# Graph message-passing block: gathered edge filters, scatter-add, residual and normalization

A Trainium2 kernel in raw Bass, and a series of changes to it. Each change is traced through the code, then its result is given.

The kernel handles 50000 edges as 98 groups of up to 512, spread over 128 partitions with `R = 4` edges each. In the first phase GpSimd gathers node rows into `xg`, the tensor engine transposes them and forms filters and messages from float32r high and low parts, and the scalar and vector engines evaluate the softplus and split each operand. Edges of a group that share a source are summed through `same`; GpSimd then scatter-adds the `sums` slots into `acc`, which the sync engine has filled with the output bias less `LOG2`. A second phase reads `acc` back, applies softplus and `Wo2`, adds twice the input and normalizes each row. The tensor, scalar and vector engines run their stages through `run(...)`, where a lag shifts a stage to later steps, and counting semaphores order the buffers between engines.

## The inputs

The reference program's inputs, by name, type and shape:

~~~text
x: float32 [50000, 256]
src: int32 [50000]
dst: int32 [50000]
edge_attr_64: float32 [50000, 64]
edge_weight1: float32 [50000, 1]
L0_gnn_W_in2f: float32 [256, 256]
L0_gnn_Wf1: float32 [64, 256]
L0_gnn_bf1: float32 [256]
L0_gnn_Wf2: float32 [256, 256]
L0_gnn_bf2: float32 [256]
L0_gnn_Wo1: float32 [256, 256]
L0_gnn_bo1: float32 [256]
L0_gnn_Wo2: float32 [256, 256]
L0_gnn_bo2: float32 [256]
~~~

## The kernel

This version passes the check below.

~~~python
from contextlib import ExitStack
import concourse.bass as bass
from concourse import mybir
ALU = mybir.AluOpType
ACT = mybir.ActivationFunctionType
F32 = mybir.dt.float32
F32R = mybir.dt.float32r
I32 = mybir.dt.int32
P = 128
R = 4
RING = 12
XRING = 11
ARING = 2
SRING = 2
AHEAD = 23
EARLY_CLEARS = 8
FIRST_CLEARS = 36
CLEARS_A_STEP = 16
LOG2 = 0.6931471805599453
LN_MAX = 40.0
EPS = 1e-5
class Group:
    def __init__(self, number, parity, nth, rows):
        self.n, self.par, self.nth, self.rows = number, parity, nth, rows
        self.p = rows // R
        self.slot = number % RING
        self.xs = number % XRING
        self.xnth = number // XRING + 1
        self.last = number - RING
def wait(eng, sem, value):
    if isinstance(value, int) and value <= 0:
        return
    eng.wait_ge(sem, value)
def build(nc, t, out):
    N, D = t["x"].shape
    E = N
    G, A = t["edge_attr_64"].shape[:2]
    H = D // P
    ROWS = R * P
    assert D == 2 * P and 2 * A == P and G == -(-E // ROWS) and E % R == 0
    TAIL = E - (G - 1) * ROWS
    def group(n):
        return Group(n, n % 2, n // 2 + 1, ROWS if n < G - 1 else TAIL)
    def run(*stages, before={}):
        for s in range(G + max(lag for _, lag in stages)):
            if s in before:
                before[s]()
            for stage, lag in stages:
                if 0 <= s - lag < G:
                    stage(group(s - lag))
    acc = nc.dram_tensor("acc", [N + R * P, D], F32, kind="Internal").ap()
    with ExitStack() as ctx:
        def sb(name, shape, dt=F32):
            return ctx.enter_context(nc.sbuf_tensor(name, shape, dt))
        def sem(name):
            return ctx.enter_context(nc.semaphore(name))
        pair = [ctx.enter_context(nc.psum_tensor(f"pair{i}", [P, 2, 512], F32)) for i in range(4)]
        bank = [pair[i // 2][:, i % 2] for i in range(8)]
        ident = sb("ident", [P, P])
        later = sb("later", [P, R, P])
        ones_r = sb("ones_r", [P, P], F32R)
        sums = sb("sums", [P, RING, R, D])
        w_in, wf2, wo1 = (sums[:, k // 2, k % 2 * H:(k % 2 + 1) * H] for k in range(3))
        w_in_h, w_in_l, wf2_h, wf2_l, wo1_h, wo1_l = (
            sb(n, [P, H, D], F32R) for n in ("w_in_h", "w_in_l", "wf2_h", "wf2_l", "wo1_h", "wo1_l"))
        wo2_h, wo2_l = w_in_h, w_in_l
        bo1, bo2, wf1, bo2_l = (sums[:, RING - 1, k] for k in range(4))
        bo2_h, ones = sums[:, RING - 2, 0].bitcast(F32R), sums[:, RING - 2, 1, 0:P]
        bo2_l = bo2_l.bitcast(F32R)
        wf1_h = sb("wf1_h", [P, D], F32R)
        wf1_hl = sb("wf1_hl", [P, D], F32R)
        bf1, bf2 = (sb(n, [P, H]) for n in ("bf1", "bf2"))
        neg_bf1 = sb("neg_bf1", [P, H])
        bf1_two = sb("bf1_two", [P, H, 2])
        bias_w = sb("bias_w", [P, H])
        bo2_hl = sb("bo2_hl", [P, D], F32R)
        src_i = sums[:, 2, 0:2].rearrange("p k d -> p (k d)")[:, 0:R * G].bitcast(I32).rearrange("p (r g) -> p r g", r=R)
        src_t, wgt_t = (sb(n, [P, R, G]) for n in ("src_t", "wgt_t"))
        dst_t = sb("dst_t", [P, R, G], I32)
        spare_i = sb("spare_i", [P, 1], I32)
        spare_f = sb("spare_f", [P, R])
        to_spare = sb("to_spare", [P, R, G])
        half = sb("half", [P, 1])
        neg_half = sb("neg_half", [P, R])
        CLEAR = 2
        fill = sb("fill", [P, CLEAR, D])
        attr = sb("attr", [P, ARING, ROWS])
        srcb = sb("srcb", [P, SRING, ROWS], I32)
        xg = sb("xg", [P, XRING, R, D])
        src_ix = [sb(f"src_ix{k}", [P, R], I32) for k in range(RING)]
        x_h, x_l = (sb(n, [P, 2, H, R, P], F32R) for n in ("x_h", "x_l"))
        a_h, a_l = (sb(n, [P, R, P], F32R) for n in ("a_h", "a_l"))
        zs, ssp = (sb(n, [P, H, 512]) for n in ("zs", "ssp"))
        ssp_h, ssp_l = (sb(n, [P, 2, H, R, P], F32R) for n in ("ssp_h", "ssp_l"))
        FROM = [0, 4, 7, 9]
        same = sb("same", [P, 2, R * (R + 1) // 2, P], F32R)
        alike = sb("alike", [P, 2, R])
        move = sb("move", [P, R])
        h_sb, msg = (sb(n, [P, H, 512]) for n in ("h_sb", "msg"))
        msg_h, msg_l = (sb(n, [P, H, R, P], F32R) for n in ("msg_h", "msg_l"))
        m_h, m_l = (sb(n, [P, R, D], F32R) for n in ("m_h", "m_l"))
        MRING, DEPTH, NRING = 4, 3, 4
        m_in = sums[:, 0:MRING]
        res = sums[:, MRING:MRING + DEPTH]
        normed = sums[:, MRING + DEPTH:MRING + DEPTH + NRING]
        x_in = xg
        grown = [zs, h_sb]
        ssp2, ssp2_h, ssp2_l = [ssp, msg], ssp_h, ssp_l
        wo2 = attr[:, G % ARING].rearrange("p (h d) -> p h d", h=H)
        squares = srcb[:].rearrange("p u c -> p (u c)").bitcast(F32).rearrange("p (r d) -> p r d", d=D)
        total, neg_mean, square, veps, rstd = (sb(n, [P, DEPTH, R]) for n in ("total", "neg_mean", "square", "veps", "rstd"))
        dve_own = sem("dve_own")
        dst_in, src_in, wgt_in, tab_made = sem("dst_in"), sem("src_in"), sem("wgt_in"), sem("tab_made")
        bo1_in, fill_made, cleared = sem("bo1_in"), sem("fill_made"), sem("cleared")
        made = sem("made")
        bo2_zero, bo2_in = sem("bo2_zero"), sem("bo2_in")
        wf1_in, w_in_in, b_in, wf2_in, wo1_in, wo2_in = (sem(n) for n in ("wf1_in", "w_in_in", "b_in", "wf2_in", "wo1_in", "wo2_in"))
        w_in_cast, wf2_cast, wo1_cast, wo2_cast = (sem(n) for n in ("w_in_cast", "wf2_cast", "wo1_cast", "wo2_cast"))
        wf1_made, w_in_made, wf2_made, wo1_made, wo2_made = (sem(n) for n in ("wf1_made", "w_in_made", "wf2_made", "wo1_made", "wo2_made"))
        two_made, bias_ps, bias_made = sem("two_made"), sem("bias_ps"), sem("bias_made")
        attr_in = [sem(f"attr_in{u}") for u in range(ARING)]
        srcb_in = [sem(f"srcb_in{u}") for u in range(SRING)]
        xg_in = [sem(f"xg_in{u}") for u in range(XRING)]
        added = sem("added")
        src_ready = sem("src_ready")
        same_ready = sem("same_ready")
        move_ready = sem("move_ready")
        xt_ps = sem("xt_ps")
        xh_sb, xl_sb = sem("xh_sb"), sem("xl_sb")
        ah_sb, al_sb = sem("ah_sb"), sem("al_sb")
        z_ps = sem("z_ps")
        abs_sb, exp_sb, ln_sb, ssp_sb, ssph_sb, sspl_sb = (
            sem(n) for n in ("abs_sb", "exp_sb", "ln_sb", "ssp_sb", "ssph_sb", "sspl_sb"))
        h_ps, w_ps = sem("h_ps"), sem("w_ps")
        h_kept = sem("h_kept")
        msg_sb = sem("msg_sb")
        msgh_sb, msgl_sb = sem("msgh_sb"), sem("msgl_sb")
        m_ps = sem("m_ps")
        mh_sb, ml_sb = sem("mh_sb"), sem("ml_sb")
        y_ps, y_sb = sem("y_ps"), sem("y_sb")
        pool_step = sem("pool_step")
        m_got = [sem(f"m_got{u}") for u in range(MRING)]
        x_got = [sem(f"x_got{u}") for u in range(XRING)]
        mt_ps = sem("mt_ps")
        exp2, ln2, ssp2_sb, ssp2h_sb, ssp2l_sb = (sem(n) for n in ("exp2", "ln2", "ssp2_sb", "ssp2h_sb", "ssp2l_sb"))
        o_ps = sem("o_ps")
        res_sb, mean_sb = sem("res_sb"), sem("mean_sb")
        square_sb, square_dve = sem("square_sb"), sem("square_dve")
        veps_sb = sem("veps_sb")
        rstd_sb, norm_sb = sem("rstd_sb"), sem("norm_sb")
        stored = [sem(f"stored{u}") for u in range(NRING)]
        block = ctx.enter_context(nc.Block())
        CLEARS = N // P // CLEAR
        TABLES = 1 + R
        assert N // P % CLEAR == 0
        CLEAR_REST = len(range(CLEARS * CLEAR * P, N + R * P, CLEAR * P))
        def rows_of(ap, g):
            return ap[bass.ds(g.n * ROWS, g.rows)]
        def xg_count(g):
            return sum(16 * R for n in range(g.xs, g.n + 1, XRING))
        def col(table, r, g):
            return table[0:g.p, r, bass.ds(g.n, 1)]
        @block.sync
        def _(sp):
            def load_attr(n):
                g, u = group(n), n % ARING
                wait(sp, al_sb, n - ARING + 1)
                for k in range(2):
                    sp.dma_start(attr[k * A:(k + 1) * A, u], t["edge_attr_64"][n]).then_inc(attr_in[u], 16)
            def load_src(n):
                g, u = group(n), n % SRING
                wait(sp, same_ready, (n - SRING + 1) * R)
                sp.dma_start(srcb[:, u], t["src_rows"][n].partition_broadcast(P)).then_inc(srcb_in[u], 16)
            sp.dma_start(dst_t[:].rearrange("p r g -> p (r g)"), t["dst"].rearrange("p r g -> p (r g)")).then_inc(dst_in, 16)
            load_attr(0)
            sp.dma_start(bo1, t["L0_gnn_bo1"].partition_broadcast(P)).then_inc(bo1_in, 16)
            sp.dma_start(src_i.rearrange("p r g -> p (r g)"), t["src"].rearrange("p r g -> p (r g)")).then_inc(src_in, 16)
            sp.dma_start(wgt_t[:].rearrange("p r g -> p (r g)"), t["edge_weight1"].rearrange("p r g -> p (r g)")).then_inc(wgt_in, 16)
            load_attr(1)
            load_src(0)
            sp.wait_ge(fill_made, 1)
            clears = 0
            def clear_to(count):
                nonlocal clears
                for c in range(clears, min(count, CLEARS)):
                    sp.dma_start(acc[c * CLEAR * P:(c + 1) * CLEAR * P, :].rearrange("(p k) d -> p (k d)", k=CLEAR), fill[:, 0:CLEAR].rearrange("p k d -> p (k d)")).then_inc(cleared, 16)
                clears = max(clears, min(count, CLEARS))
            clear_to(EARLY_CLEARS)
            sp.wait_ge(xg_in[0], 16 * R)
            clear_to(FIRST_CLEARS)
            for a in range(CLEARS * CLEAR * P, N + R * P, CLEAR * P):
                b = min(a + CLEAR * P, N + R * P)
                sp.dma_start(acc[a:b, :].rearrange("(p k) d -> p (k d)", k=CLEAR), fill[0:(b - a) // CLEAR].rearrange("p k d -> p (k d)")).then_inc(cleared, 16)
            for n in range(2, G + 1):
                if n < G:
                    load_attr(n)
                load_src(n - 1)
                clear_to(FIRST_CLEARS + (n - 1) * CLEARS_A_STEP)
            assert clears == CLEARS
            wait(sp, al_sb, G - ARING + 1)
            sp.dma_start(wo2, t["L0_gnn_Wo2"]).then_inc(wo2_in, 16)
            def fetch_m(g):
                if g.n == 0:
                    sp.wait_ge(added, 16 * R * G)
                wait(sp, mt_ps, (g.n - MRING + 1) * H)
                sp.dma_start(m_in[0:g.p, g.n % MRING].rearrange("p r d -> p (r d)"), rows_of(acc, g).rearrange("(p r) d -> p (r d)", r=R)).then_inc(m_got[g.n % MRING], 16)
            def fetch_x(g):
                if g.n < XRING:
                    sp.wait_ge(xt_ps, 2 * max(n + 1 for n in range(G) if n % XRING == g.xs))
                wait(sp, res_sb, g.n - XRING + 1)
                sp.dma_start(x_in[0:g.p, g.xs].rearrange("p r d -> p (r d)"), rows_of(t["x"], g).rearrange("(p r) d -> p (r d)", r=R)).then_inc(x_got[g.xs], 16)
            def store(g):
                u = g.n % NRING
                sp.wait_ge(norm_sb, g.n + 1)
                sp.dma_start(rows_of(out, g).rearrange("(p r) d -> p (r d)", r=R), normed[0:g.p, u].rearrange("p r d -> p (r d)")).then_inc(stored[u], 16)
            for n in range(G - XRING, G):
                fetch_x(group(n % XRING))
            for s in range(G + 8):
                if s < G:
                    fetch_m(group(s))
                if 8 <= s:
                    store(group(s - 8))
                if XRING <= s - 1 < G:
                    fetch_x(group(s - 1))
            for u in range(NRING):
                sp.wait_ge(stored[u], 16 * len(range(u, G, NRING)))
        @block.gpsimd
        def _(pool):
            pool.memset(ident[:], 0.0).then_inc(pool_step, 1)
            pool.memset(later[:], 1.0).then_inc(pool_step, 1)
            pool.memset(neg_half[:], -0.5).then_inc(made, 1)
            pool.memset(half[:], 0.5).then_inc(made, 1)
            pool.memset(ones, 1.0).then_inc(made, 1)
            pool.memset(bo2, 0.0).then_inc(bo2_zero, 1)
            pool.iota(spare_i[:], [[0, 1]], base=N, channel_multiplier=1).then_inc(made, 1)
            pool.wait_ge(pool_step, 2)
            pool.affine_select(out=ident[:], in_=ident[:], compare_op=ALU.not_equal, fill=1.0, base=0,
                               pattern=[[-1, P]], channel_multiplier=1).then_inc(made, 1)
            pool.affine_select(out=later[:, 0], in_=later[:, 0], compare_op=ALU.is_ge, fill=0.0, base=0,
                               pattern=[[1, P]], channel_multiplier=-1).then_inc(made, 1)
            def gather(r):
                def stage(g):
                    if g.n == 0 and r == 0:
                        pool.wait_ge(dst_in, 16)
                    if r == 0:
                        wait(pool, xt_ps, (g.n - XRING + 1) * 2)
                    pool.indirect_dma_start(xg[0:g.p, g.xs, r], None, t["x"],
                                            bass.IndirectOffsetOnAxis(ap=dst_t[0:g.p, r, g.n:g.n + 1], axis=0)).then_inc(xg_in[g.xs], 16)
                return stage
            def scatter(r):
                def stage(g):
                    if r == 0:
                        if g.n == 0:
                            pool.wait_ge(cleared, 16 * (CLEARS + CLEAR_REST))
                        pool.wait_ge(src_ready, g.n + 1)
                        wait(pool, added, g.n * R * 16)
                    if r % 2 == 0:
                        pool.wait_ge(y_sb, g.n * 2 + r // 2 + 1)
                    pool.indirect_dma_start(acc, bass.IndirectOffsetOnAxis(ap=src_ix[g.slot][0:g.p, r:r + 1], axis=0),
                                            sums[0:g.p, g.slot, r], None, compute_op=ALU.add).then_inc(added, 16)
                return stage
            gathered = 0
            def gather_to(count):
                nonlocal gathered
                while gathered < min(count, G * R):
                    gather(gathered % R)(group(gathered // R))
                    gathered += 1
            gather_to(AHEAD * R)
            for n in range(G):
                for r in range(R):
                    scatter(r)(group(n))
                gather_to(AHEAD * R + (n + 1) * (G - AHEAD) * R // (G - 4))
            def norm(g):
                u = g.n % DEPTH
                pool.wait_ge(square_sb, g.n + 1)
                pool.wait_ge(square_dve, g.n + 1)
                pool.tensor_scalar(veps[0:g.p, u], square[0:g.p, u], 1.0 / D, EPS, ALU.mult, ALU.add).then_inc(veps_sb, 1)
                pool.wait_ge(veps_sb, g.n + 1)
                pool.tensor_tensor(rstd[0:g.p, u], veps[0:g.p, u], neg_half[0:g.p], ALU.pow).then_inc(rstd_sb, 1)
                pool.wait_ge(rstd_sb, g.n + 1)
                wait(pool, stored[g.n % NRING], g.n // NRING * 16)
                for r in range(R):
                    last = pool.tensor_scalar(normed[0:g.p, g.n % NRING, r], res[0:g.p, u, r], neg_mean[0:g.p, u, r:r + 1],
                                              rstd[0:g.p, u, r:r + 1], ALU.add, ALU.mult)
                last.then_inc(norm_sb, 1)
            run((norm, 0))
        @block.tensor
        def _(pe):
            pe.wait_ge(made, 6)
            def filter_bias():
                pe.wait_ge(two_made, 2)
                pe.wait_ge(wf2_in, 16)
                for m in range(H):
                    for k in range(H):
                        last = pe.matmul(bank[5][:, 2 * m:2 * m + 2], wf2[:, k, m * P:(m + 1) * P], bf1_two[:, k], start=k == 0, stop=k == H - 1)
                last.then_inc(bias_ps, 1)
            def three(o, stat_h, stat_l, mov_h, mov_l):
                terms = [ab for sh, sl, mh, ml in zip(stat_h, stat_l, mov_h, mov_l) for ab in ((sh, mh), (sh, ml), (sl, mh))]
                for n, (a, b) in enumerate(terms):
                    last = pe.matmul(o, a, b, start=n == 0, stop=n == len(terms) - 1)
                return last
            def turn_x(q):
                def stage(g):
                    pe.wait_ge(xg_in[g.xs], xg_count(g))
                    wait(pe, xl_sb, (g.n - 1) * 2 + q + 1)
                    for h in range(H):
                        for k in range(2):
                            c = (h * 2 + k) * P
                            last = pe.transpose(bank[q][:, c:c + g.p], xg[0:g.p, g.xs, 2 * q + k, h * P:(h + 1) * P], ident[0:g.p, 0:g.p])
                    last.then_inc(xt_ps, 1)
                return stage
            def filter1(g):
                if g.n == 0:
                    pe.wait_ge(wf1_made, 1)
                pe.wait_ge(al_sb, g.n + 1)
                wait(pe, ssp_sb, g.n * H)
                for h in range(H):
                    o = bank[2 + h][:].rearrange("m (r e) -> m r e", r=R)[:, :, 0:g.p]
                    pe.matmul(o, wf1_hl[:, h * P:(h + 1) * P], a_h[:, :, 0:g.p], start=True, stop=False)
                    last = pe.matmul(o, wf1_hl[:, h * P:(h + 1) * P], a_l[:, :, 0:g.p], start=False, stop=True)
                last.then_inc(z_ps, 1)
            def transposed(m, psum, w_h, w_l, in_h, in_l):
                cols = slice(m * P, (m + 1) * P)
                return three(psum, [w_h[:, k, cols] for k in range(H)], [w_l[:, k, cols] for k in range(H)], in_h, in_l)
            def h_of(m):
                def stage(g):
                    if g.n == 0:
                        pe.wait_ge(w_in_made, 1)
                    if m == 0:
                        pe.wait_ge(xl_sb, g.n * 2 + 2)
                    wait(pe, h_kept, g.n * H + m)
                    transposed(m, bank[4][:].rearrange("f (r e) -> f r e", r=R)[:, :, 0:g.p], w_in_h, w_in_l,
                               [x_h[:, g.par, k, :, 0:g.p] for k in range(H)], [x_l[:, g.par, k, :, 0:g.p] for k in range(H)]).then_inc(h_ps, 1)
                return stage
            def w_of(m):
                def stage(g):
                    if g.n == 0:
                        pe.wait_ge(wf2_made, 1)
                        pe.wait_ge(bias_made, 1)
                    if m == 0:
                        pe.wait_ge(sspl_sb, g.n * H + H)
                    wait(pe, msg_sb, g.n * H + m)
                    transposed(m, bank[5][:].rearrange("f (r e) -> f r e", r=R)[:, :, 0:g.p], wf2_h, wf2_l,
                               [ssp_h[:, g.par, k, :, 0:g.p] for k in range(H)], [ssp_l[:, g.par, k, :, 0:g.p] for k in range(H)]).then_inc(w_ps, 1)
                return stage
            def out1(q):
                def stage(g):
                    if g.n == 0:
                        pe.wait_ge(wo1_made, 1)
                    if q == 0:
                        pe.wait_ge(msgl_sb, g.n * H + H)
                    wait(pe, ml_sb, g.n * R + 2 * q)
                    for k in range(2):
                        last = three(bank[6][0:g.p, k * D:(k + 1) * D],
                                     [msg_h[:, h, 2 * q + k, 0:g.p] for h in range(H)], [msg_l[:, h, 2 * q + k, 0:g.p] for h in range(H)],
                                     [wo1_h[:, h] for h in range(H)], [wo1_l[:, h] for h in range(H)])
                    last.then_inc(m_ps, 1)
                return stage
            def summed(q):
                def stage(g):
                    pe.wait_ge(ml_sb, g.n * R + 2 * q + 2)
                    if q == 0:
                        pe.wait_ge(same_ready, g.n * R + R)
                    wait(pe, y_sb, g.n * 2 + q)
                    for k in range(2):
                        b = 2 * q + k
                        o = bank[7][0:g.p, k * D:(k + 1) * D]
                        for a in range(b + 1):
                            for m in (m_h, m_l):
                                last = pe.matmul(o, same[0:g.p, g.par, FROM[a] + b - a, 0:g.p], m[0:g.p, a],
                                                 start=a == 0 and m is m_h, stop=a == b and m is m_l)
                    last.then_inc(y_ps, 1)
                return stage
            run((w_of(1), 2), (summed(0), 3), (h_of(0), 1), (summed(1), 3), (filter1, 0), (turn_x(0), 0),
                (out1(0), 2), (turn_x(1), 0), (w_of(0), 1), (h_of(1), 1), (out1(1), 2), before={1: filter_bias})
            def turn2(h):
                def stage(g):
                    pe.wait_ge(m_got[g.n % MRING], (g.n // MRING + 1) * 16)
                    wait(pe, ssp2_sb, g.n - 1)
                    for r in range(R):
                        last = pe.transpose(pair[g.par][:, h, r * P:r * P + g.p], m_in[0:g.p, g.n % MRING, r, h * P:(h + 1) * P], ident[0:g.p, 0:g.p])
                    last.then_inc(mt_ps, 1)
                return stage
            def out2(q):
                def stage(g):
                    if g.n == 0:
                        pe.wait_ge(wo2_made, 3)
                    pe.wait_ge(ssp2l_sb, g.n + 1)
                    wait(pe, res_sb, g.n - 1)
                    for k in range(2):
                        r = 2 * q + k
                        o = pair[2 + g.par][0:g.p, q, k * D:(k + 1) * D]
                        pe.matmul(o, ones_r[:, 0:g.p], bo2_hl[:], start=True, stop=False)
                        for h in range(H):
                            for sp2, w in ((ssp2_h, wo2_h), (ssp2_h, wo2_l), (ssp2_l, wo2_h)):
                                last = pe.matmul(o, sp2[:, g.par, h, r, 0:g.p], w[:, h, :], start=False, stop=h == H - 1 and sp2 is ssp2_l)
                    last.then_inc(o_ps, 1)
                return stage
            run((turn2(0), 0), (turn2(1), 0), (out2(0), 2), (out2(1), 2))
        @block.scalar
        def _(act):
            for k in range(2):
                act.dma_start(wf1[k * A:(k + 1) * A, :], t["L0_gnn_Wf1"]).then_inc(wf1_in, 16)
            for b, name in ((bf1, "L0_gnn_bf1"), (bf2, "L0_gnn_bf2")):
                act.dma_start(b[:], t[name]).then_inc(b_in, 16)
            for w, name, got in ((w_in, "L0_gnn_W_in2f", w_in_in), (wf2, "L0_gnn_Wf2", wf2_in), (wo1, "L0_gnn_Wo1", wo1_in)):
                act.dma_start(w, t[name]).then_inc(got, 16)
            act.wait_ge(bo2_zero, 1)
            act.dma_start(bo2[0:2], t["L0_gnn_bo2"].partition_broadcast(2)).then_inc(bo2_in, 16)
            act.preload_act_table_set("natural_log_exp_and_others")
            def weights():
                for w, wh, got, count, done in ((w_in, w_in_h, w_in_in, 16, w_in_cast), (wf2, wf2_h, wf2_in, 16, wf2_cast),
                                                (wo1, wo1_h, wo1_in, 16, wo1_cast)):
                    act.wait_ge(got, count)
                    act.activation(wh[:], w, ACT.Copy).then_inc(done, 1)
            def high(out_, in_, done):
                act.activation(out_, in_, ACT.Copy).then_inc(done, 1)
            def x_high(q):
                def stage(g):
                    act.wait_ge(xt_ps, g.n * 2 + q + 1)
                    wait(act, h_ps, (g.n - 1) * H)
                    high(x_h[:, g.par, :, 2 * q:2 * q + 2, 0:g.p], bank[q][:].rearrange("f (h k e) -> f h k e", h=H, k=2)[:, :, :, 0:g.p], xh_sb)
                return stage
            def a_high(g):
                act.wait_ge(attr_in[g.n % ARING], (g.n // ARING + 1) * 32)
                wait(act, z_ps, g.n)
                high(a_h[:, :, 0:g.p], attr[:, g.n % ARING].rearrange("f (r e) -> f r e", r=R)[:, :, 0:g.p], ah_sb)
            def absolute(h):
                def stage(g):
                    if g.n == 0:
                        act.wait_ge(b_in, 16 * 2)
                    act.wait_ge(z_ps, g.n + 1)
                    wait(act, ssp_sb, (g.n - 1) * H + h + 1)
                    act.activation(zs[:, h], bank[2 + h][:], ACT.Abs, bias=bf1[:, h:h + 1]).then_inc(abs_sb, 1)
                return stage
            def expo(h):
                def stage(g):
                    act.wait_ge(abs_sb, g.n * H + h + 1)
                    act.activation(zs[:, h], zs[:, h], ACT.Exp, scale=-1.0).then_inc(exp_sb, 1)
                return stage
            def loga(h):
                def stage(g):
                    act.wait_ge(exp_sb, g.n * H + h + 1)
                    act.activation(zs[:, h], zs[:, h], ACT.Ln, bias=half[:], scale=0.5).then_inc(ln_sb, 1)
                return stage
            def ssp_high(h):
                def stage(g):
                    act.wait_ge(ssp_sb, g.n * H + h + 1)
                    wait(act, w_ps, (g.n - 1) * H)
                    high(ssp_h[:, g.par, h], ssp[:, h].rearrange("m (r e) -> m r e", r=R), ssph_sb)
                return stage
            def keep_h(m):
                def stage(g):
                    act.wait_ge(h_ps, g.n * H + m + 1)
                    wait(act, msg_sb, (g.n - 1) * H + m + 1)
                    act.activation(h_sb[:, m], bank[4][:], ACT.Copy).then_inc(h_kept, 1)
                return stage
            def msg_high(m):
                def stage(g):
                    act.wait_ge(msg_sb, g.n * H + m + 1)
                    wait(act, m_ps, g.n * 2)
                    high(msg_h[:, m], msg[:, m].rearrange("f (r e) -> f r e", r=R), msgh_sb)
                return stage
            def m_high(q):
                def stage(g):
                    if g.n == 0:
                        act.wait_ge(wgt_in, 16)
                    act.wait_ge(m_ps, g.n * 2 + q + 1)
                    wait(act, y_ps, g.n * 2)
                    for k in range(2):
                        r = 2 * q + k
                        act.activation(m_h[0:g.p, r], bank[6][0:g.p, k * D:(k + 1) * D], ACT.Copy, scale=col(wgt_t, r, g)).then_inc(mh_sb, 1)
                return stage
            def keep_y(q):
                def stage(g):
                    act.wait_ge(y_ps, g.n * 2 + q + 1)
                    wait(act, added, (g.last + 1) * R * 16)
                    act.activation(sums[0:g.p, g.slot, 2 * q:2 * q + 2].rearrange("e k d -> e (k d)"), bank[7][0:g.p], ACT.Copy).then_inc(y_sb, 1)
                return stage
            run((keep_y(0), 4), (msg_high(1), 3), (ssp_high(0), 2), (ssp_high(1), 2), (keep_h(0), 2), (absolute(0), 1),
                (absolute(1), 1), (expo(0), 1), (m_high(0), 3), (keep_y(1), 4), (expo(1), 1), (x_high(0), 1), (loga(0), 1),
                (loga(1), 1), (x_high(1), 1), (keep_h(1), 2), (m_high(1), 3), (a_high, 0), (msg_high(0), 2), before={1: weights})
            act.wait_ge(wo2_in, 16)
            act.wait_ge(h_ps, G * H)
            act.activation(wo2_h[:], wo2, ACT.Copy).then_inc(wo2_cast, 1)
            def expo2(g):
                act.wait_ge(mt_ps, g.n * H + H)
                wait(act, ssp2_sb, g.n - 1)
                act.activation(grown[g.par][:].rearrange("m h n -> m (h n)"), pair[g.par][:].rearrange("m h n -> m (h n)"), ACT.Exp).then_inc(exp2, 1)
            def loga2(g):
                act.wait_ge(exp2, g.n + 1)
                z = grown[g.par][:].rearrange("m h n -> m (h n)")
                act.activation(z, z, ACT.Ln, bias=half[:]).then_inc(ln2, 1)
            def ssp2_high(g):
                act.wait_ge(ssp2_sb, g.n + 1)
                wait(act, o_ps, (g.n - 1) * 2)
                act.activation(ssp2_h[:, g.par].rearrange("m h r e -> m (h r e)"), ssp2[g.par][:].rearrange("m h n -> m (h n)"), ACT.Copy).then_inc(ssp2h_sb, 1)
            def deviation(g):
                u = g.n % DEPTH
                act.wait_ge(mean_sb, g.n + 1)
                wait(act, square_sb, g.n)
                wait(act, veps_sb, g.n - DEPTH + 1)
                for r in range(R - 1):
                    last = act.activation(squares[0:g.p, r], res[0:g.p, u, r], ACT.Square,
                                          bias=neg_mean[0:g.p, u, r:r + 1], accum_out=square[0:g.p, u, r:r + 1])
                last.then_inc(square_sb, 1)
            run((expo2, 0), (ssp2_high, 1), (loga2, 0), (deviation, 3))
        @block.vector
        def _(dve):
            def low(out_, whole, high, done, count=1):
                dve.tensor_tensor(out_, whole, high.bitcast(F32), ALU.subtract).then_inc(done, count)
            dve.wait_ge(bo1_in, 16)
            dve.tensor_scalar(fill[:], bo1.unsqueeze(1).to_broadcast([P, CLEAR, D]), LOG2, None, ALU.subtract).then_inc(fill_made, 1)
            dve.wait_ge(wf1_in, 16 * 2)
            dve.tensor_copy(wf1_h[:], wf1).then_inc(dve_own, 1)
            dve.tensor_copy(wf1_hl[0:A], wf1[0:A]).then_inc(dve_own, 1)
            dve.wait_ge(dve_own, 2)
            low(wf1_hl[A:P], wf1[A:P], wf1_h[A:P], wf1_made)
            def first_weights():
                dve.wait_ge(b_in, 16 * 2)
                for k in range(2):
                    dve.tensor_copy(bf1_two[:, :, k], bf1[:]).then_inc(two_made, 1)
                dve.wait_ge(w_in_cast, 1)
                low(w_in_l[:], w_in, w_in_h[:], w_in_made)
                dve.wait_ge(wf2_cast, 1)
                low(wf2_l[:], wf2, wf2_h[:], wf2_made)
                dve.tensor_scalar(neg_bf1[:], bf1[:], -1.0, None, ALU.mult).then_inc(dve_own, 1)
                dve.wait_ge(bias_ps, 1)
                dve.tensor_tensor(bias_w[:], bf2[:], bank[5][:, 0:2 * H:2], ALU.add).then_inc(bias_made, 1)
                dve.wait_ge(dve_own, 3)
                dve.wait_ge(bias_made, 1)
            def tables():
                dve.wait_ge(wo1_cast, 1)
                low(wo1_l[:], wo1, wo1_h[:], wo1_made)
                dve.wait_ge(src_in, 16)
                dve.tensor_copy(src_t[:], src_i).then_inc(tab_made, 1)
                dve.wait_ge(made, 6)
                for r in range(R):
                    dve.tensor_scalar(spare_f[:, r:r + 1], spare_i[:], float(r * P), None, ALU.add).then_inc(dve_own, 1)
                dve.wait_ge(dve_own, 3 + R)
                dve.wait_ge(tab_made, 1)
                dve.wait_ge(wgt_in, 16)
                for r in range(R):
                    dve.tensor_scalar(to_spare[:, r], src_t[:, r], -1.0, spare_f[:, r:r + 1], ALU.mult, ALU.add).then_inc(tab_made, 1)
                dve.wait_ge(tab_made, TABLES)
            def second_weights():
                dve.tensor_copy(ones_r[:], ones).then_inc(wo2_made, 1)
                dve.wait_ge(bo2_in, 16)
                dve.tensor_copy(bo2_h, bo2).then_inc(dve_own, 1)
                dve.wait_ge(dve_own, 4 + R)
                low(bo2_l, bo2, bo2_h, dve_own)
                dve.wait_ge(dve_own, 5 + R)
                dve.tensor_scalar(bo2, bo2_l.bitcast(F32), ident[:, 1:2], None, ALU.mult).then_inc(dve_own, 1)
                dve.wait_ge(dve_own, 6 + R)
                dve.scalar_tensor_tensor(out=bo2_hl[:], in0=bo2_h.bitcast(F32), scalar=ident[:, 0:1], in1=bo2,
                                         op0=ALU.mult, op1=ALU.add).then_inc(wo2_made, 1)
            def x_low(q):
                def stage(g):
                    dve.wait_ge(xh_sb, g.n * 2 + q + 1)
                    wait(dve, h_ps, (g.n - 1) * H)
                    low(x_l[:, g.par, :, 2 * q:2 * q + 2, 0:g.p], bank[q][:].rearrange("f (h k e) -> f h k e", h=H, k=2)[:, :, :, 0:g.p],
                        x_h[:, g.par, :, 2 * q:2 * q + 2, 0:g.p], xl_sb)
                return stage
            def a_low(g):
                dve.wait_ge(ah_sb, g.n + 1)
                wait(dve, z_ps, g.n)
                low(a_l[:, :, 0:g.p], attr[:, g.n % ARING].rearrange("f (r e) -> f r e", r=R)[:, :, 0:g.p], a_h[:, :, 0:g.p], al_sb)
            def compare(g):
                dve.wait_ge(srcb_in[g.n % SRING], (g.n // SRING + 1) * 16)
                wait(dve, y_ps, (g.n - 1) * 2)
                sources = srcb[0:g.p, g.n % SRING].rearrange("x (r e) -> x r e", r=R)[:, :, 0:g.p]
                for a in range(R):
                    dve.scalar_tensor_tensor(out=same[0:g.p, g.par, FROM[a]:FROM[a] + R - a, 0:g.p], in0=sources[:, a:R],
                                             scalar=col(src_t, a, g), in1=later[0:g.p, 0:R - a, 0:g.p], op0=ALU.is_equal, op1=ALU.mult,
                                             accum_out=alike[0:g.p, g.par, a:a + 1]).then_inc(same_ready, 1)
            def target(g):
                dve.wait_ge(same_ready, g.n * R + R)
                dve.scalar_tensor_tensor(out=move[0:g.p], in0=alike[0:g.p, g.par], scalar=1.0,
                                         in1=to_spare[0:g.p, :, bass.ds(g.n, 1)].squeeze(2), op0=ALU.is_gt, op1=ALU.mult).then_inc(move_ready, 1)
                dve.wait_ge(move_ready, g.n + 1)
                wait(dve, added, (g.last + 1) * R * 16)
                dve.tensor_tensor(src_ix[g.slot][0:g.p], move[0:g.p], src_t[0:g.p, :, bass.ds(g.n, 1)].squeeze(2), ALU.add).then_inc(src_ready, 1)
            def message(m):
                def stage(g):
                    dve.wait_ge(h_kept, g.n * H + m + 1)
                    dve.wait_ge(w_ps, g.n * H + m + 1)
                    wait(dve, msgl_sb, (g.n - 1) * H + m + 1)
                    dve.scalar_tensor_tensor(out=msg[:, m], in0=bank[5][:], scalar=bias_w[:, m:m + 1], in1=h_sb[:, m],
                                             op0=ALU.add, op1=ALU.mult).then_inc(msg_sb, 1)
                return stage
            def msg_low(m):
                def stage(g):
                    dve.wait_ge(msgh_sb, g.n * H + m + 1)
                    wait(dve, m_ps, g.n * 2)
                    low(msg_l[:, m], msg[:, m].rearrange("f (r e) -> f r e", r=R), msg_h[:, m], msgl_sb)
                return stage
            def m_low(q):
                def stage(g):
                    wait(dve, y_ps, g.n * 2)
                    dve.wait_ge(mh_sb, g.n * R + 2 * q + 2)
                    for k in range(2):
                        r = 2 * q + k
                        dve.scalar_tensor_tensor(out=m_l[0:g.p, r], in0=bank[6][0:g.p, k * D:(k + 1) * D], scalar=col(wgt_t, r, g),
                                                 in1=m_h[0:g.p, r].bitcast(F32), op0=ALU.mult, op1=ALU.subtract).then_inc(ml_sb, 1)
                return stage
            def softplus(h):
                def stage(g):
                    dve.wait_ge(ln_sb, g.n * H + h + 1)
                    wait(dve, sspl_sb, (g.n - 1) * H + h + 1)
                    dve.scalar_tensor_tensor(out=ssp[:, h], in0=bank[2 + h][:], scalar=neg_bf1[:, h:h + 1], in1=zs[:, h],
                                             op0=ALU.max, op1=ALU.add).then_inc(ssp_sb, 1)
                return stage
            def ssp_low(h):
                def stage(g):
                    dve.wait_ge(ssph_sb, g.n * H + h + 1)
                    wait(dve, w_ps, (g.n - 1) * H)
                    low(ssp_l[:, g.par, h], ssp[:, h].rearrange("m (r e) -> m r e", r=R), ssp_h[:, g.par, h], sspl_sb)
                return stage
            run((m_low(0), 3), (message(0), 2), (x_low(0), 1), (softplus(0), 1), (softplus(1), 1), (x_low(1), 1),
                (m_low(1), 3), (message(1), 2), (a_low, 0), (msg_low(0), 2), (target, 3), (msg_low(1), 2), (ssp_low(0), 1),
                (ssp_low(1), 1), (compare, 2), before={1: first_weights, 2: tables, 3: second_weights})
            dve.wait_ge(wo2_cast, 1)
            low(wo2_l[:], wo2, wo2_h[:], wo2_made)
            def softplus_2(g):
                dve.wait_ge(ln2, g.n + 1)
                wait(dve, ssp2l_sb, g.n - 1)
                dve.scalar_tensor_tensor(out=ssp2[g.par][:].rearrange("m h n -> m (h n)"), in0=grown[g.par][:].rearrange("m h n -> m (h n)"), scalar=LN_MAX,
                                         in1=pair[g.par][:].rearrange("m h n -> m (h n)"), op0=ALU.min, op1=ALU.max).then_inc(ssp2_sb, 1)
            def ssp2_low(g):
                dve.wait_ge(ssp2h_sb, g.n + 1)
                wait(dve, o_ps, (g.n - 1) * 2)
                low(ssp2_l[:, g.par].rearrange("m h r e -> m (h r e)"), ssp2[g.par][:].rearrange("m h n -> m (h n)"),
                    ssp2_h[:, g.par].rearrange("m h r e -> m (h r e)"), ssp2l_sb)
            def residual(g):
                u = g.n % DEPTH
                dve.wait_ge(x_got[g.xs], g.xnth * 16)
                wait(dve, norm_sb, g.n - DEPTH + 1)
                for r in range(R):
                    if r % 2 == 0:
                        dve.wait_ge(o_ps, g.n * 2 + r // 2 + 1)
                    last = dve.scalar_tensor_tensor(out=res[0:g.p, u, r], in0=x_in[0:g.p, g.xs, r], scalar=2.0,
                                                    in1=pair[2 + g.par][0:g.p, r // 2, (r % 2) * D:(r % 2 + 1) * D],
                                                    op0=ALU.mult, op1=ALU.add, accum_out=total[0:g.p, u, r:r + 1])
                last.then_inc(res_sb, 1)
                dve.wait_ge(res_sb, g.n + 1)
                dve.tensor_scalar(neg_mean[0:g.p, u], total[0:g.p, u], -1.0 / D, None, ALU.mult).then_inc(mean_sb, 1)
            def deviation_last(g):
                u, r = g.n % DEPTH, R - 1
                dve.wait_ge(mean_sb, g.n + 1)
                wait(dve, veps_sb, g.n - DEPTH + 1)
                wait(dve, square_dve, g.n)
                dve.scalar_tensor_tensor(out=squares[0:g.p, r], in0=res[0:g.p, u, r], scalar=neg_mean[0:g.p, u, r:r + 1], in1=res[0:g.p, u, r],
                                         op0=ALU.add, op1=ALU.mult, accum_out=square[0:g.p, u, r:r + 1]).then_inc(square_dve, 1)
            run((ssp2_low, 1), (deviation_last, 3), (softplus_2, 0), (residual, 2))
_OUT = (50000, 256)
def kernel(**inputs):
    import numpy as np
    import concourse.bacc as bacc
    from concourse.bass_utils import run_bass_kernel_spmd
    nc = bacc.Bacc("TRN2", target_bir_lowering=False, num_devices=1)
    arrays, t = {}, {}
    E = inputs["src"].shape[0]
    G = -(-E // (P * R))
    def by_group(a):
        a = np.asarray(a).reshape(E, -1)
        return np.concatenate([a, np.zeros((G * P * R - E, a.shape[1]), a.dtype)]).reshape(G, P, R, -1)
    laid = dict(inputs)
    laid["src_rows"] = by_group(inputs["src"]).transpose(0, 2, 1, 3).reshape(G, R * P)
    for name in ("src", "dst", "edge_weight1"):
        laid[name] = by_group(inputs[name]).reshape(G, P, R).transpose(1, 2, 0)
    laid["edge_attr_64"] = by_group(inputs["edge_attr_64"]).transpose(0, 3, 2, 1).reshape(G, -1, R * P)
    for name in ("W_in2f", "Wf2", "Wo1", "Wo2"):
        w = np.asarray(inputs["L0_gnn_" + name])
        laid["L0_gnn_" + name] = w.reshape(-1, P, w.shape[1]).transpose(1, 0, 2)
    for name in ("bf1", "bf2"):
        laid["L0_gnn_" + name] = np.asarray(inputs["L0_gnn_" + name]).reshape(-1, P).T
    for name, value in laid.items():
        a = np.ascontiguousarray(value)
        arrays[f"in_{name}"] = a
        t[name] = nc.dram_tensor(f"in_{name}", a.shape, mybir.dt.from_np(a.dtype), kind="ExternalInput").ap()
    out = nc.dram_tensor("out_0", _OUT, F32, kind="ExternalOutput").ap()
    build(nc, t, out)
    return run_bass_kernel_spmd(nc, [arrays], core_ids=[0]).results[0]["out_0"]
~~~

## The check

Each version is built for the chip and then run in the instruction-level simulator with its race detector on. The run must end, and the outputs must be finite and agree with the reference within bounds. A version can fail by a data race (a PSUM bank conflict among them), a semaphore race, a deadlock, NaN or inf, wrong values, a read of memory that it has not written, or a refusal by the build. The simulator fills memory that was never written with NaN and refuses most reads of bytes that still belong to an earlier tile.

## Change 1, to the kernel above

~~~diff
--- before.py
+++ after.py
@@ -185,8 +185,6 @@
                 for c in range(clears, min(count, CLEARS)):
                     sp.dma_start(acc[c * CLEAR * P:(c + 1) * CLEAR * P, :].rearrange("(p k) d -> p (k d)", k=CLEAR), fill[:, 0:CLEAR].rearrange("p k d -> p (k d)")).then_inc(cleared, 16)
                 clears = max(clears, min(count, CLEARS))
-            clear_to(EARLY_CLEARS)
-            sp.wait_ge(xg_in[0], 16 * R)
             clear_to(FIRST_CLEARS)
             for a in range(CLEARS * CLEAR * P, N + R * P, CLEAR * P):
                 b = min(a + CLEAR * P, N + R * P)
~~~

This change removes the early `clear_to(EARLY_CLEARS)` call and the sync engine's wait on `xg_in[0]`, so the first `FIRST_CLEARS` clears of `acc` are queued in one run. Two things are to be checked: whether every later `sp` transfer keeps the ordering it needs without the `xg_in[0]` wait, and whether `cleared` still reaches the count that the first `scatter` waits for, with each clear issued once.

`xg_in[0]` is raised by the gathers, and 64 means that group 0 is in `xg`. The clears read `fill` and write `acc`; `sp.wait_ge(fill_made, 1)` stands ahead of all of them. Later transfers carry their own waits: `load_attr(n)` on `al_sb` n - 1, `load_src(n)` on `same_ready` 4(n - 1), `wo2` on `al_sb` 97, `fetch_m` on `added`. `fetch_x` writes `xg`, but waits for `xt_ps`, which `turn_x` raises after its own wait on `xg_in`. No transfer drew its order from the removed line.

With N = 50000, `CLEARS` is 195 and `CLEAR_REST` is 3. `clear_to(FIRST_CLEARS)` issues clears 0 to 35. Pass n then asks for 36 + 16(n - 1), which is 196 at n = 11 and is capped at 195. `range(clears, min(count, CLEARS))` resumes where it stopped, so each clear goes out once. Pass 11 needs `al_sb` 10 and `same_ready` 36, both reached without `added`, which the vector and scalar engines first await for group 12. `cleared` totals 16 * 198 = 3168, the full count `scatter` wants.

Verdict: it passes the check.

Result: the version passed the check.

## Change 2, on top of change 1

~~~diff
--- before.py
+++ after.py
@@ -8,14 +8,13 @@
 I32 = mybir.dt.int32
 P = 128
 R = 4
-RING = 12
-XRING = 11
+RING = 13
+XRING = 10
 ARING = 2
 SRING = 2
-AHEAD = 23
-EARLY_CLEARS = 8
-FIRST_CLEARS = 36
-CLEARS_A_STEP = 16
+AHEAD = 22
+FIRST_CLEARS = 24
+CLEARS_A_STEP = 15
 LOG2 = 0.6931471805599453
 LN_MAX = 40.0
 EPS = 1e-5
@@ -369,8 +368,8 @@
                                                  start=a == 0 and m is m_h, stop=a == b and m is m_l)
                     last.then_inc(y_ps, 1)
                 return stage
-            run((w_of(1), 2), (summed(0), 3), (h_of(0), 1), (summed(1), 3), (filter1, 0), (turn_x(0), 0),
-                (out1(0), 2), (turn_x(1), 0), (w_of(0), 1), (h_of(1), 1), (out1(1), 2), before={1: filter_bias})
+            run((w_of(1), 2), (h_of(0), 1), (summed(1), 3), (out1(0), 2), (filter1, 0), (out1(1), 2), (turn_x(0), 0),
+                (w_of(0), 1), (turn_x(1), 0), (h_of(1), 1), (summed(0), 2), before={1: filter_bias})
             def turn2(h):
                 def stage(g):
                     pe.wait_ge(m_got[g.n % MRING], (g.n // MRING + 1) * 16)
@@ -514,19 +513,21 @@
             dve.tensor_copy(wf1_hl[0:A], wf1[0:A]).then_inc(dve_own, 1)
             dve.wait_ge(dve_own, 2)
             low(wf1_hl[A:P], wf1[A:P], wf1_h[A:P], wf1_made)
-            def first_weights():
+            def biases():
                 dve.wait_ge(b_in, 16 * 2)
                 for k in range(2):
                     dve.tensor_copy(bf1_two[:, :, k], bf1[:]).then_inc(two_made, 1)
+                dve.tensor_scalar(neg_bf1[:], bf1[:], -1.0, None, ALU.mult).then_inc(dve_own, 1)
+                dve.wait_ge(dve_own, 3)
+            def first_weights():
                 dve.wait_ge(w_in_cast, 1)
                 low(w_in_l[:], w_in, w_in_h[:], w_in_made)
                 dve.wait_ge(wf2_cast, 1)
                 low(wf2_l[:], wf2, wf2_h[:], wf2_made)
-                dve.tensor_scalar(neg_bf1[:], bf1[:], -1.0, None, ALU.mult).then_inc(dve_own, 1)
                 dve.wait_ge(bias_ps, 1)
                 dve.tensor_tensor(bias_w[:], bf2[:], bank[5][:, 0:2 * H:2], ALU.add).then_inc(bias_made, 1)
-                dve.wait_ge(dve_own, 3)
                 dve.wait_ge(bias_made, 1)
+                tables()
             def tables():
                 dve.wait_ge(wo1_cast, 1)
                 low(wo1_l[:], wo1, wo1_h[:], wo1_made)
@@ -563,14 +564,16 @@
                 dve.wait_ge(ah_sb, g.n + 1)
                 wait(dve, z_ps, g.n)
                 low(a_l[:, :, 0:g.p], attr[:, g.n % ARING].rearrange("f (r e) -> f r e", r=R)[:, :, 0:g.p], a_h[:, :, 0:g.p], al_sb)
-            def compare(g):
-                dve.wait_ge(srcb_in[g.n % SRING], (g.n // SRING + 1) * 16)
-                wait(dve, y_ps, (g.n - 1) * 2)
-                sources = srcb[0:g.p, g.n % SRING].rearrange("x (r e) -> x r e", r=R)[:, :, 0:g.p]
-                for a in range(R):
+            def compare(a):
+                def stage(g):
+                    if a == 0:
+                        dve.wait_ge(srcb_in[g.n % SRING], (g.n // SRING + 1) * 16)
+                        wait(dve, y_ps, (g.n - 1) * 2)
+                    sources = srcb[0:g.p, g.n % SRING].rearrange("x (r e) -> x r e", r=R)[:, :, 0:g.p]
                     dve.scalar_tensor_tensor(out=same[0:g.p, g.par, FROM[a]:FROM[a] + R - a, 0:g.p], in0=sources[:, a:R],
                                              scalar=col(src_t, a, g), in1=later[0:g.p, 0:R - a, 0:g.p], op0=ALU.is_equal, op1=ALU.mult,
                                              accum_out=alike[0:g.p, g.par, a:a + 1]).then_inc(same_ready, 1)
+                return stage
             def target(g):
                 dve.wait_ge(same_ready, g.n * R + R)
                 dve.scalar_tensor_tensor(out=move[0:g.p], in0=alike[0:g.p, g.par], scalar=1.0,
@@ -614,9 +617,9 @@
                     wait(dve, w_ps, (g.n - 1) * H)
                     low(ssp_l[:, g.par, h], ssp[:, h].rearrange("m (r e) -> m r e", r=R), ssp_h[:, g.par, h], sspl_sb)
                 return stage
-            run((m_low(0), 3), (message(0), 2), (x_low(0), 1), (softplus(0), 1), (softplus(1), 1), (x_low(1), 1),
-                (m_low(1), 3), (message(1), 2), (a_low, 0), (msg_low(0), 2), (target, 3), (msg_low(1), 2), (ssp_low(0), 1),
-                (ssp_low(1), 1), (compare, 2), before={1: first_weights, 2: tables, 3: second_weights})
+            run((softplus(1), 1), (message(1), 2), (a_low, 0), (ssp_low(0), 1), (msg_low(1), 2), (ssp_low(1), 1), (target, 2),
+                (compare(0), 1), (compare(1), 1), (m_low(0), 2), (compare(2), 1), (compare(3), 1), (m_low(1), 2), (message(0), 1), (x_low(0), 0),
+                (msg_low(0), 1), (softplus(0), 0), (x_low(1), 0), before={0: biases, 1: first_weights, 3: second_weights})
             dve.wait_ge(wo2_cast, 1)
             low(wo2_l[:], wo2, wo2_h[:], wo2_made)
             def softplus_2(g):
~~~

This change resizes the rings and clear schedule, reorders the tensor and vector stages, some at shorter lags, splits `compare`, and adds `biases`. Two things are to be checked: whether every wait in the new tensor and vector orders can be met under the scalar engine's unchanged order, and whether `neg_bf1`, `src_t` and `to_spare` are written before `softplus`, `compare` and `target` first read them.

Tensor and vector step `s` pair with scalar step `s + 1`, whose lags are one larger. Only `a_high` has lag 0, and for group `s` it needs `filter1` of `s - 1`. Scalar step `s + 1` runs `keep_y(0)`, freeing `summed(1)` for `s - 3`; `msg_high(1)`, feeding `msg_low(1)` and `out1(0)`; `ssp_high` for `w_of(0)`; `keep_h(0)` for `h_of(1)`. Then `absolute` needs `filter1` of `s`, which `a_low` already opened, and `m_high(0)` follows `out1(0)` and frees `out1(1)`. Every wait points backward. Outside the pool, `added` is first awaited by `target` of group 13, vector step 15. The first `scatter` needs 198 clears, all issued by pass n = 13 (`al_sb` 12, `same_ready` 44: vector step 11), and gathers to group 21 (`xt_ps` 24: tensor step 11).

`biases` writes `neg_bf1` and waits for `dve_own` 3 ahead of vector step 0, where `softplus(0)` starts. `first_weights`, ahead of step 1, ends in `tables()`, which waits for `tab_made` 5: `src_t` and four `to_spare` rows. `compare(0)` starts in step 1, `target` in step 2.

Verdict: it passes the check.

Result: the version passed the check.

## Change 3, on top of change 2

~~~diff
--- before.py
+++ after.py
@@ -405,11 +405,14 @@
             act.wait_ge(bo2_zero, 1)
             act.dma_start(bo2[0:2], t["L0_gnn_bo2"].partition_broadcast(2)).then_inc(bo2_in, 16)
             act.preload_act_table_set("natural_log_exp_and_others")
+            def cast(w, wh, got, done):
+                act.wait_ge(got, 16)
+                act.activation(wh[:], w, ACT.Copy).then_inc(done, 1)
+            def first_weights():
+                cast(w_in, w_in_h, w_in_in, w_in_cast)
             def weights():
-                for w, wh, got, count, done in ((w_in, w_in_h, w_in_in, 16, w_in_cast), (wf2, wf2_h, wf2_in, 16, wf2_cast),
-                                                (wo1, wo1_h, wo1_in, 16, wo1_cast)):
-                    act.wait_ge(got, count)
-                    act.activation(wh[:], w, ACT.Copy).then_inc(done, 1)
+                cast(wf2, wf2_h, wf2_in, wf2_cast)
+                cast(wo1, wo1_h, wo1_in, wo1_cast)
             def high(out_, in_, done):
                 act.activation(out_, in_, ACT.Copy).then_inc(done, 1)
             def x_high(q):
@@ -474,9 +477,9 @@
                     wait(act, added, (g.last + 1) * R * 16)
                     act.activation(sums[0:g.p, g.slot, 2 * q:2 * q + 2].rearrange("e k d -> e (k d)"), bank[7][0:g.p], ACT.Copy).then_inc(y_sb, 1)
                 return stage
-            run((keep_y(0), 4), (msg_high(1), 3), (ssp_high(0), 2), (ssp_high(1), 2), (keep_h(0), 2), (absolute(0), 1),
-                (absolute(1), 1), (expo(0), 1), (m_high(0), 3), (keep_y(1), 4), (expo(1), 1), (x_high(0), 1), (loga(0), 1),
-                (loga(1), 1), (x_high(1), 1), (keep_h(1), 2), (m_high(1), 3), (a_high, 0), (msg_high(0), 2), before={1: weights})
+            run((keep_y(0), 3), (ssp_high(0), 1), (ssp_high(1), 1), (a_high, 0), (msg_high(1), 2), (keep_h(0), 1), (keep_y(1), 3),
+                (m_high(0), 2), (absolute(0), 0), (absolute(1), 0), (expo(0), 0), (m_high(1), 2), (x_high(0), 0), (expo(1), 0),
+                (loga(0), 0), (msg_high(0), 1), (x_high(1), 0), (keep_h(1), 1), (loga(1), 0), before={0: first_weights, 1: weights})
             act.wait_ge(wo2_in, 16)
             act.wait_ge(h_ps, G * H)
             act.activation(wo2_h[:], wo2, ACT.Copy).then_inc(wo2_cast, 1)
@@ -513,21 +516,19 @@
             dve.tensor_copy(wf1_hl[0:A], wf1[0:A]).then_inc(dve_own, 1)
             dve.wait_ge(dve_own, 2)
             low(wf1_hl[A:P], wf1[A:P], wf1_h[A:P], wf1_made)
-            def biases():
+            def first_weights():
                 dve.wait_ge(b_in, 16 * 2)
                 for k in range(2):
                     dve.tensor_copy(bf1_two[:, :, k], bf1[:]).then_inc(two_made, 1)
-                dve.tensor_scalar(neg_bf1[:], bf1[:], -1.0, None, ALU.mult).then_inc(dve_own, 1)
-                dve.wait_ge(dve_own, 3)
-            def first_weights():
                 dve.wait_ge(w_in_cast, 1)
                 low(w_in_l[:], w_in, w_in_h[:], w_in_made)
                 dve.wait_ge(wf2_cast, 1)
                 low(wf2_l[:], wf2, wf2_h[:], wf2_made)
+                dve.tensor_scalar(neg_bf1[:], bf1[:], -1.0, None, ALU.mult).then_inc(dve_own, 1)
                 dve.wait_ge(bias_ps, 1)
                 dve.tensor_tensor(bias_w[:], bf2[:], bank[5][:, 0:2 * H:2], ALU.add).then_inc(bias_made, 1)
+                dve.wait_ge(dve_own, 3)
                 dve.wait_ge(bias_made, 1)
-                tables()
             def tables():
                 dve.wait_ge(wo1_cast, 1)
                 low(wo1_l[:], wo1, wo1_h[:], wo1_made)
@@ -619,7 +620,7 @@
                 return stage
             run((softplus(1), 1), (message(1), 2), (a_low, 0), (ssp_low(0), 1), (msg_low(1), 2), (ssp_low(1), 1), (target, 2),
                 (compare(0), 1), (compare(1), 1), (m_low(0), 2), (compare(2), 1), (compare(3), 1), (m_low(1), 2), (message(0), 1), (x_low(0), 0),
-                (msg_low(0), 1), (softplus(0), 0), (x_low(1), 0), before={0: biases, 1: first_weights, 3: second_weights})
+                (msg_low(0), 1), (softplus(0), 0), (x_low(1), 0), before={1: first_weights, 2: tables, 3: second_weights})
             dve.wait_ge(wo2_cast, 1)
             low(wo2_l[:], wo2, wo2_h[:], wo2_made)
             def softplus_2(g):
~~~

This change runs most scalar stages one step earlier, splits the weight casts over two steps, folds `biases` back into `first_weights`, and runs `tables` at step 2. Two things are to be checked: whether `neg_bf1` is written before `softplus(0)` first reads it at lag 0, and whether `src_t` is written before `compare(0)` first reads it at lag 1.

`neg_bf1` is written by `dve.tensor_scalar(neg_bf1[:], bf1[:], -1.0, None, ALU.mult)`, which now sits in the vector `first_weights`; `before={1: first_weights, 2: tables, 3: second_weights}` runs that ahead of step 1. `(softplus(0), 0)` has lag 0, so it serves group 0 in step 0 and takes `neg_bf1[:, h:h + 1]` as its scalar. Step 0 lets it through. `a_high` and `a_low` open `filter1`; `z_ps` 1 opens `absolute`, `expo` and `loga(0)`, all at scalar lag 0; `turn_x(0)` feeds `x_high(0)` and `x_low(0)`. `ln_sb` reaches 1, and the `sspl_sb` wait has value -1 and is skipped. `softplus(0)` therefore reads column 0 of `neg_bf1` one step before its write. The `ALU.max` would take bytes that nothing has written yet.

`src_t` is written by `tables`, ahead of step 2, while `(compare(0), 1)` reads it for group 0 in step 1. That is a second read ahead of its write. The vector engine passes through step 0 before step 1, so the `neg_bf1` read is met first.

Verdict: it reads memory that it has not written, or goes out of bounds.

Result: the version read memory that it had not written, or went out of bounds.

~~~text
RuntimeError: Attempt to read data for sbuf tensor neg_bf1 (id: 20) accessed memory that's uninitialized
~~~

## Change 4, to the kernel above

~~~diff
--- before.py
+++ after.py
@@ -565,14 +565,16 @@
                 dve.wait_ge(ah_sb, g.n + 1)
                 wait(dve, z_ps, g.n)
                 low(a_l[:, :, 0:g.p], attr[:, g.n % ARING].rearrange("f (r e) -> f r e", r=R)[:, :, 0:g.p], a_h[:, :, 0:g.p], al_sb)
-            def compare(g):
-                dve.wait_ge(srcb_in[g.n % SRING], (g.n // SRING + 1) * 16)
-                wait(dve, y_ps, (g.n - 1) * 2)
-                sources = srcb[0:g.p, g.n % SRING].rearrange("x (r e) -> x r e", r=R)[:, :, 0:g.p]
-                for a in range(R):
+            def compare(a):
+                def stage(g):
+                    if a == 0:
+                        dve.wait_ge(srcb_in[g.n % SRING], (g.n // SRING + 1) * 16)
+                        wait(dve, y_ps, (g.n - 1) * 2)
+                    sources = srcb[0:g.p, g.n % SRING].rearrange("x (r e) -> x r e", r=R)[:, :, 0:g.p]
                     dve.scalar_tensor_tensor(out=same[0:g.p, g.par, FROM[a]:FROM[a] + R - a, 0:g.p], in0=sources[:, a:R],
                                              scalar=col(src_t, a, g), in1=later[0:g.p, 0:R - a, 0:g.p], op0=ALU.is_equal, op1=ALU.mult,
                                              accum_out=alike[0:g.p, g.par, a:a + 1]).then_inc(same_ready, 1)
+                return stage
             def target(g):
                 dve.wait_ge(same_ready, g.n * R + R)
                 dve.scalar_tensor_tensor(out=move[0:g.p], in0=alike[0:g.p, g.par], scalar=1.0,
@@ -584,8 +586,7 @@
                 def stage(g):
                     dve.wait_ge(h_kept, g.n * H + m + 1)
                     dve.wait_ge(w_ps, g.n * H + m + 1)
-                    wait(dve, msgl_sb, (g.n - 1) * H + m + 1)
-                    dve.scalar_tensor_tensor(out=msg[:, m], in0=bank[5][:], scalar=bias_w[:, m:m + 1], in1=h_sb[:, m],
+                    dve.scalar_tensor_tensor(out=bank[5][:], in0=bank[5][:], scalar=bias_w[:, m:m + 1], in1=h_sb[:, m],
                                              op0=ALU.add, op1=ALU.mult).then_inc(msg_sb, 1)
                 return stage
             def msg_low(m):
~~~

This change turns `compare` into a function of `a` that returns a stage, and makes `message` write its product to `bank[5]` without its wait on `msgl_sb`. Two things are to be checked: whether the vector `run` list executes all `R` comparisons of each group so that `same_ready` reaches the awaited counts, and whether `msg_high` and `msg_low` read the buffer that `message` writes.

The vector list still holds `(compare, 2)`, and `run` executes `stage(group(s - lag))`. This binds the group to `a`, defines the inner `stage` and returns it, and `run` drops the return value. No comparison issues, so `same_ready` stays 0. For group 0, `target` in vector step 3 and `summed(0)` in tensor step 3 each await 4: a stall, but one that begins at step 3.

`message` now has `out=bank[5][:]`, while `msg_high` still copies `msg[:, m]` and `msg_low` subtracts from it. `softplus_2` writes `msg`, as `ssp2[1]`, only after the main loop. For group 0, `message(0)` runs in vector step 2 once `keep_h(0)` and `w_of(0)` are done, and raises `msg_sb` to 1. Scalar step 2 ends with `msg_high(0)`; ahead of it `a_high` needs `load_attr(2)`, which waits only for `al_sb` 1. None of this awaits `same_ready`. `msg_high(0)` thus reads `msg[:, 0]` with nothing written there, a step ahead of the stall. The copy would carry unwritten bytes into the messages.

Verdict: it reads memory that it has not written, or goes out of bounds.

Result: the version read memory that it had not written, or went out of bounds.

~~~text
RuntimeError: Attempt to read data for sbuf tensor msg (id: 60) accessed memory that's uninitialized
~~~
